# A change to a kernel

A Trainium2 kernel in raw Bass. Each change is traced through the code before it is run; then its result is given, and at the end why.

## The inputs

The reference program's inputs, by name, type and shape:

~~~text
L0_attn_x: float32 [8, 512, 128]
L0_attn_wq: float32 [1024, 128]
L0_attn_wk: float32 [1024, 128]
L0_attn_wv: float32 [1024, 128]
L0_attn_wo: float32 [128, 1024]
L0_ffn_ew: float32 [6, 3]
L0_ffn_act_w: float32 [6]
L0_ffn_We: float32 [20, 128, 128]
L0_ffn_be: float32 [20, 128]
L0_ffn_Wq: float32 [6, 128, 128]
L0_ffn_Wk: float32 [6, 128, 128]
L0_ffn_Wv: float32 [6, 128, 128]
L0_ffn_Wo: float32 [6, 128, 128]
L0_ffn_ln_g: float32 [128]
L0_ffn_ln_b: float32 [128]
~~~

## The kernel

This version passes the check below. Parts that the changes do not touch are left out, as marked.

~~~python
from contextlib import ExitStack
import numpy as np
import concourse.bass as bass
import concourse.mybir as mybir
F32 = mybir.dt.float32
BF16 = mybir.dt.bfloat16
F32R = mybir.dt.float32r
ACT = mybir.ActivationFunctionType
ALU = mybir.AluOpType
AX = mybir.AxisListType
P = 128
B, S, D = 8, 512, 128
CH = S // P
# ... lines 14 to 66 left out
def fold_weights(nc, ew, act_w, We, be, Wq, Wk, Wv, Wo, folded):
# ... lines 68 to 70 left out
    with ExitStack() as ctx:
        def sb(name, shape, dt=F32):
            return ctx.enter_context(nc.sbuf_tensor(name, shape, dt))
        def sem(name):
            return ctx.enter_context(nc.semaphore(name))
# ... lines 76 to 82 left out
        ident = sb("f_ident", [P, P])
# ... lines 84 to 88 left out
        ps_t = [ctx.enter_context(nc.psum_tensor(f"f_pt{i}", [P, 512], F32)) for i in range(2)]
        ps_w = [ctx.enter_context(nc.psum_tensor(f"f_pw{i}", [P, 512], F32)) for i in range(2)]
        ps_b = ctx.enter_context(nc.psum_tensor("f_pb", [P, 512], F32))
# ... lines 92 to 111 left out
        BO = BIAS + 3 * CELLS
# ... lines 113 to 126 left out
        def _(pool):
            pool.memset(ident[:, :], 0.0).then_inc(ident_ready, 1)
            pool.wait_ge(ident_ready, 1)
            pool.affine_select(out=ident[:, :], in_=ident[:, :], compare_op=ALU.not_equal, fill=1.0, base=0,
                               pattern=[[-1, P]], channel_multiplier=1).then_inc(ident_ready, 1)
        @block.tensor
        def _(pe):
            pe.wait_ge(loaded, 16 * LOADS)
            pe.wait_ge(ident_ready, 2)
            pe.transpose(ps_b[:, 0:n_edges], be_rows[:, :], ident[0:n_edges, 0:n_edges]).then_inc(be_turned, 1)
            def weights(c):
                return w_qk[:, 0, c, :], w_qk[:, 1, c, :], w4[:, 2, c, :]
            for c in range(CELLS + 1):
                if c < CELLS:
                    if c >= 2:
                        pe.wait_ge(weT_ready, c - 1)
                    for n, e in enumerate(edges[c]):
                        mm = pe.transpose(ps_t[c % 2][:, n * P:(n + 1) * P], we[:, e, :], ident[:, :])
                    mm.then_inc(we_turned, 1)
                if c >= 1:
# ... lines 147 to 152 left out
                    for n in range(3):
                        mm = pe.matmul(ps_w[b % 2][:, n * P:(n + 1) * P], weT[:, b % 2, n, :], weights(b)[n],
                                       start=True, stop=True)
                    mm.then_inc(products, 1)
            pe.wait_ge(be_ready, 1)
            for c in range(CELLS):
                for n, e in enumerate(edges[c]):
                    at = BIAS + n * CELLS + c
                    mm = pe.matmul(ps_b[:, at:at + 1], weights(c)[n], be_cols[:, e:e + 1], start=True, stop=True)
            mm.then_inc(biases, 1)
            pe.wait_ge(bv_ready, 1)
            pe.wait_ge(qk_bias_ready, 2)
            for c in range(CELLS):
                mm = pe.matmul(ps_b[:, BO + c:BO + c + 1], w4[:, 3, c, :], bv[:, c:c + 1], start=True, stop=True)
            mm.then_inc(bo_product, 1)
        @block.scalar
        def _(act):
            act.wait_ge(loaded, 16 * LOADS)
            for n in range(2):
                for c in range(CELLS):
                    i = act.activation(w_qk[:, n, c, :].rearrange("p (a d h) -> p a d h", a=2, h=4),
                                       w4[:, n, c, :].rearrange("p (a h d) -> p a d h", a=2, h=4), ACT.Copy)
            i.then_inc(reordered, 1)
            for c in range(CELLS):
# ... lines 177 to 179 left out
                act.activation(weT[:, c % 2, :, :], ps_t[c % 2][:, 0:3 * P].rearrange("p (n k) -> p n k", n=3),
                               ACT.Copy).then_inc(weT_ready, 1)
        @block.vector
        def _(dve):
# ... lines 184 to 188 left out
            def scale(c, col, src, by, also=1.0):
                return dve.tensor_scalar(out[:, c, col:col + P], src, by, also, ALU.mult, ALU.mult)
            for c in range(CELLS):
# ... lines 192 to 194 left out
                i = dve.tensor_tensor(out=bq[:, c:c + 1], in0=be_cols[:, e:e + 1], in1=ew_t[:, 3 * c:3 * c + 1],
                                      op=ALU.mult)
# ... lines 197 to 206 left out
            dve.tensor_tensor(out=bv[:, :], in0=bias(2), in1=ew_of[:, 2, :], op=ALU.mult).then_inc(bv_ready, 1)
            dve.tensor_tensor(out=out[:, :, C_QK + 2 * P], in0=bias(1), in1=ew_of[:, 1, :],
                              op=ALU.mult).then_inc(qk_bias_ready, 1)
            dve.scalar_tensor_tensor(out=out[:, :, C_QK + 2 * P + 1], in0=bias(0), scalar=DH ** -0.5,
                                     in1=ew_of[:, 0, :], op0=ALU.mult, op1=ALU.mult).then_inc(qk_bias_ready, 1)
            dve.wait_ge(bo_product, 1)
            dve.tensor_tensor(out=bo[:, :], in0=ps_b[:, BO:BO + CELLS], in1=aw_t[:, :],
                              op=ALU.mult).then_inc(bo_scaled, 1)
# ... lines 215 to 218 left out
def ffn(nc, name, sems, x_in, x_out, ln_g, ln_b, folded, first_group, groups):
# ... lines 220 to 222 left out
    with ExitStack() as ctx:
        def sb(what, shape, dt=F32):
            return ctx.enter_context(nc.sbuf_tensor(f"{name}_{what}", shape, dt))
        def bank(what, dt=F32, n=512):
            return ctx.enter_context(nc.psum_tensor(f"{name}_{what}", [P, n], dt))
        def sem(what):
            return sems(f"ffn_{what}")
        def own_sem(what):
            return ctx.enter_context(nc.semaphore(f"{name}_{what}"))
        nodes = sb("nodes", [P, STREAMS * SLOTS, S])
        queries = [sb(f"queries{p}", [2 * HEAD_ROWS, H // 2, S]) for p in range(2)]
        keys = [sb(f"keys{p}", [2 * HEAD_ROWS, H // 2, S]) for p in range(2)]
        q_parts = [sb(f"q_parts{p}", [P, 2, S], F32R) for p in range(2)]
        k_parts = [sb(f"k_parts{p}", [P, 2, S], F32R) for p in range(2)]
        values = [sb(f"values{p}", [P, CH, H, 2 * DH]) for p in range(2)]
        v_source = [sb(f"v_source{p}", [P, S]) for p in range(2)]
        probs = [sb(f"probs{g}", [P, 4, CH, S]) for g in range(2)]
# ... lines 240 to 242 left out
        mixed = [sb(f"mixed{g}", [P, S]) for g in range(2)]
        inv_sum = sb("inv_sum", [P, 2, CH, 4])
        ctx_tok = sb("ctx_tok", [P, CH, H, DH])
        ctx_feat = sb("ctx_feat", [P, S])
# ... lines 247 to 249 left out
        ident = sb("ident", [P, P])
        zero = sb("zero", [P, S], BF16)
# ... lines 252 to 260 left out
        score_bank = [score_pair[i // 2][:, (i % 2) * S:(i % 2 + 1) * S] for i in range(CH)]
        shifted_bank = [bank(f"shifted{i}") for i in range(2)]
        mix_bank = bank("mix")
        work_bank = bank("work")
# ... lines 265 to 279 left out
        shifted_ready, exp_done = sem("shifted_ready"), sem("exp_done")
# ... lines 281 to 285 left out
        mix_turned, inv_done, ctx_done = sem("mix_turned"), sem("inv_done"), sem("ctx_done")
# ... lines 287 to 334 left out
        def max_events(j, pair):
            if j < 0:
                return max_events(j + H, pair) - MAX_EVENTS
            return 2 * j + j // 2 + (1, 3 if j % 2 else 2)[pair]
# ... lines 339 to 341 left out
        def _(pe):
            pe.wait_ge(consts_ready, 2)
            readers = []
            def claim_work():
                for r in readers:
                    wait(pe, *r)
            def to_work(*last_readers):
                readers[:] = last_readers
            def neg_turn(step, t, j):
# ... lines 351 to 354 left out
                claim_work()
                wait(pe, neg_split, st, tt, 4, u + 1)
                pe.transpose(work_bank[0:16, 0:P],
                             neg_parts[u % 2][:, :, :].rearrange("p n c -> p (n c)").bitcast(F32),
                             ident[:, :]).then_inc(neg_turned, 1)
                to_work((neg_copied, st, tt, 4, u + 1))
            def work(step, t, j, between):
                before, after = step.at(-2), step.at(2)
                tb, ta = (None if t is None else t - 2), (None if t is None else t + 2)
                if j == 0 and runs(t, 0):
                    claim_work()
                    wait(pe, v_source_ready, step, t, 1, 1)
                    wait(pe, wv_loaded[step.par], step, t, 16, 16, Step.half_count)
                    for c in range(CH):
                        mm = pe.matmul(work_bank[:, c * P:(c + 1) * P], v_source[step.par][:, c * P:(c + 1) * P],
                                       w_v[step.par][:, :], start=True, stop=True)
                    mm.then_inc(v_product, 1)
                    to_work((v_ready, step, t, 1, 1))
                if j in (1, 2) and runs(t, -2):
                    claim_work()
                    wait(pe, mixed_ready, before, tb, 2, j)
                    for c in range(CH):
                        mm = pe.transpose(work_bank[:, c * P:(c + 1) * P], mixed[j - 1][:, c * P:(c + 1) * P],
                                          ident[:, :])
                    mm.then_inc(mix_turned, 1)
                    to_work((ctx_done, before, tb, 2, j))
                if j == 3 and runs(t, -2):
                    claim_work()
                    for c in range(CH):
                        mm = pe.transpose(work_bank[:, c * P:(c + 1) * P],
                                          ctx_tok[:, c, :, :].rearrange("p h d -> p (h d)"), ident[:, :])
                    mm.then_inc(ctx_turned, 1)
                    to_work((ctx_ready, before, tb, 1, 1))
                if j == 4 and runs(t, -2):
                    claim_work()
                    wait(pe, wn_loaded[step.par], before, tb, 16, 16, Step.half_count)
                    wn = w_node[step.par]
                    pe.matmul(work_bank[:, :], wn[:, 0:P], nodes[:, before.node(q_slot), :], start=True, stop=False)
                    pe.matmul(work_bank[:, :], wn[:, P:2 * P], ctx_feat[:, :], start=False, stop=True)\
                        .then_inc(node_product, 1)
                    to_work((node_ready, before, tb, 1, 1))
                if j == 5 and runs(t, 2):
                    claim_work()
# ... lines 398 to 400 left out
                    pe.matmul(work_bank[:, :], w_qk[step.par][:, 0:P], nodes[:, after.node(k_slot), :],
                              start=True, stop=True).then_inc(k_product, 1)
                    to_work((k_hi, after, ta, 1, 1), (k_left, after, ta, 1, 1))
                if j == 6 and runs(t, 2):
                    claim_work()
                    wait(pe, node_ready, after, ta, 1, 1 - STREAMS)
                    pe.matmul(work_bank[:, :], w_qk[step.par][:, P:2 * P], nodes[:, after.node(q_slot), :],
                              start=True, stop=True).then_inc(q_product, 1)
                    to_work((q_hi, after, ta, 1, 1), (q_left, after, ta, 1, 1))
            def scores(step, t, j, i):
# ... lines 411 to 417 left out
                rows = slice(HEAD_ROWS * (j // 4), HEAD_ROWS * (j // 4) + SCORE_ROWS)
                mm = pe.matmul(score_bank[i], q[rows, j % 4, i * P:(i + 1) * P].bitcast(F32R),
                               k[rows, j % 4, :].bitcast(F32R), start=True, stop=True)
                if i % 2 or (j % 2 and i == 2):
                    mm.then_inc(scores_ready, 1)
            def shifted(step, t, j, i):
# ... lines 424 to 427 left out
                wait(pe, exp_done, st, tt, 32, 4 * h + i - 1)
# ... lines 429 to 432 left out
                rows = slice(HEAD_ROWS * (h // 4), HEAD_ROWS * (h // 4) + SHIFT_ROWS)
                pe.matmul(shifted_bank[i % 2][:, :], k[rows, h % 4, i * P:(i + 1) * P].bitcast(F32R),
                          q[rows, h % 4, :].bitcast(F32R), start=True, stop=True).then_inc(shifted_ready, 1)
            def mix(step, t, j):
# ... lines 437 to 443 left out
                wait(pe, exp_done, st, tt, 32, 16 * g + 12 + c + 1)
                for h in range(4):
                    mm = pe.matmul(mix_bank[32 * h:32 * h + 32, :], values[st.par][:, c, 4 * g + h, :],
                                   probs[g][:, h, c, :], start=(c == 0), stop=(c == CH - 1))
                mm.then_inc(mix_done, 1)
# ... lines 449 to 460 left out
            def inputs(group):
                for s in range(STREAMS):
                    pe.wait_ge(in_normed, half_norm(group * STREAMS + s))
                    for c in range(CH):
                        mm = pe.transpose(score_bank[s][:, c * P:(c + 1) * P], tokens[s][:, c, :], ident[:, :])
                    mm.then_inc(in_turned, 1)
# ... lines 467 to 476 left out
            for n in range(2 * STREAMS):
# ... lines 478 to 480 left out
                for c in range(CH):
                    cols = slice(c * P, (c + 1) * P)
                    src = tokens[s][:, c, :] if group == 0 else nodes[:, s * SLOTS + OUT_SLOT, cols]
                    mm = pe.transpose(score_bank[s][:, cols], src, ident[:, :])
                mm.then_inc(out_turned, 1)
        @block.scalar
        def _(act):
            def exp(step, t, j, i):
# ... lines 489 to 496 left out
                act.activation(probs[g][:, h % 4, i, :], shifted_bank[i % 2][:, :], ACT.Exp).then_inc(exp_done, 1)
            def mixed_out(step, t, j):
# ... lines 499 to 506 left out
                act.activation(mixed[g][:, :], mix_bank[:, :], ACT.Copy).then_inc(mixed_ready, 1)
            def neg_copy(step, t, j):
# ... lines 509 to 514 left out
                act.activation(neg_rows[u % 2][:, :], work_bank[0:16, 0:P], ACT.Copy).then_inc(neg_copied, 1)
            def work(step, t, j):
                before, after = step.at(-2), step.at(2)
                tb, ta = (None if t is None else t - 2), (None if t is None else t + 2)
                if j == 0 and runs(t, 0):
                    wait(act, v_product, step, t, 1, 1)
                    wait(act, mix_done, step, t, 8, -8)
                    act.activation(values[step.par][:, :, :, 0:DH],
                                   work_bank[:, :].rearrange("p (c h d) -> p c h d", c=CH, h=H),
                                   ACT.Copy).then_inc(v_ready, 1)
                if j == 3 and runs(t, -2):
                    wait(act, ctx_turned, before, tb, 1, 1)
                    wait(act, node_product, before, tb, 1, 0)
                    act.activation(ctx_feat[:, :], work_bank[:, :], ACT.Copy).then_inc(ctx_ready, 1)
                if j == 4 and runs(t, -2):
                    wait(act, node_product, before, tb, 1, 1)
                    act.activation(nodes[:, before.node(out_slot), :], work_bank[:, :], ACT.Identity,
                                   bias=w_node[step.par][:, 2 * P:2 * P + 1]).then_inc(node_ready, 1)
                for jj, product, parts, hi, col in ((5, k_product, k_parts, k_hi, 2 * P),
                                                    (6, q_product, q_parts, q_hi, 2 * P + 1)):
                    if j == jj and runs(t, 2):
# ... lines 536 to 538 left out
                        act.activation(parts[step.par][:, 0, :], work_bank[:, :], ACT.Identity,
# ... lines 540 to 556 left out
            def inputs(group):
                spreads(group * STREAMS, 0)
                for s in range(STREAMS):
                    act.wait_ge(in_turned, half_norm(group * STREAMS + s))
                    dst = nodes[:, s * SLOTS, :] if group == 0 else tokens[s][:, :, :].rearrange("p c n -> p (c n)")
                    act.activation(dst, score_bank[s], ACT.Copy).then_inc(in_ready, 1)
# ... lines 563 to 568 left out
        def _(dve):
            def maxima(step, t, j):
                if not runs(t, 0):
                    return
                for p in range(2):
# ... lines 574 to 578 left out
                    for n in range(parts):
                        dve.wait_ge(scores_ready, step.count(MAX_EVENTS, max_events(j, p) - (parts - 1 - n)))
                        width = 2 // parts
                        dve.tensor_reduce(neg_max[u % 2][:, col + n:col + n + width],
                                          score_pair[p][:, n * S:(n + width) * S].rearrange("p (c k) -> p c k", c=width),
                                          AX.X, ALU.max, negate=True).then_inc(max_done, 1)
            def work(step, t, j):
                before, after = step.at(-2), step.at(2)
                tb, ta = (None if t is None else t - 2), (None if t is None else t + 2)
                if j in (1, 2) and runs(t, -2):
                    g = j - 1
                    turned = work_bank[:, :].rearrange("p (c h n) -> p c h n", c=CH, h=4)
                    wait(dve, mix_turned, before, tb, 2, g + 1)
                    dve.reciprocal(inv_sum[:, g, :, :], turned[:, :, :, DH]).then_inc(inv_done, 1)
                    wait(dve, inv_done, before, tb, 2, g + 1)
                    wait(dve, ctx_turned, before, tb, 1, 0)
                    dve.tensor_tensor(out=ctx_tok[:, :, 4 * g:4 * g + 4, :], in0=turned[:, :, :, 0:DH],
                                      in1=inv_sum[:, g, :, :].unsqueeze(3).broadcast_to([P, CH, 4, DH]),
                                      op=ALU.mult).then_inc(ctx_done, 1)
                for jj, parts, hi, left, col in ((5, k_parts, k_hi, k_left, 2 * P),
                                                 (6, q_parts, q_hi, q_left, 2 * P + 1)):
                    if j == jj and runs(t, 2):
                        wait(dve, hi, after, ta, 1, 1)
                        dve.scalar_tensor_tensor(out=parts[step.par][:, 1, :], in0=work_bank[:, :],
# ... lines 603 to 623 left out
            def inputs(group):
# ... lines 625 to 628 left out
                for s in range(STREAMS):
                    n = group * STREAMS + s
                    dve.wait_ge(spread_done, norm(n))
                    dve.reciprocal(inv_spread[:, s, :], spread[:, s, :]).then_inc(inv_spread_done, 1)
                    dve.wait_ge(inv_spread_done, norm(n))
                    for c in range(CH):
                        i = dve.tensor_scalar(tokens[s][:, c, :], tokens[s][:, c, :], moments[:, s, c, 0:1],
                                              inv_spread[:, s, c:c + 1], ALU.subtract, ALU.mult)
                    i.then_inc(in_normed, 1)
            def second_inputs():
# ... lines 639 to 642 left out
                dve.tensor_scalar(gain[:, :], gain[:, :], 0.5, None, ALU.mult)
                dve.tensor_scalar(offset[:, :], offset[:, :], 0.5, None, ALU.mult).then_inc(halves_ready, 1)
# ... lines 645 to 647 left out
            for group in range(2):
# ... lines 649 to 652 left out
                for s in range(STREAMS):
                    n = group * STREAMS + s
                    dve.wait_ge(spread_done, norm(2 * STREAMS + n))
                    dve.reciprocal(inv_spread[:, s, :], spread[:, s, :]).then_inc(inv_spread_done, 1)
                    if group == 1:
                        dve.wait_ge(out_summed, half_norm(s))
                    for c in range(CH):
                        i = dve.scalar_tensor_tensor(out=tokens[s][:, c, :],
                                                     in0=score_bank[s][:, c * P:(c + 1) * P],
                                                     scalar=moments[:, s, c, 0:1], in1=gain[:, :],
                                                     op0=ALU.subtract, op1=ALU.mult)
# ... lines 664 to 668 left out
                    for c in range(CH):
                        cols = slice(c * P, (c + 1) * P)
                        i = dve.scalar_tensor_tensor(out=res[:, cols], in0=tokens[s][:, c, :],
                                                     scalar=inv_spread[:, s, c:c + 1], in1=res[:, cols],
                                                     op0=ALU.mult, op1=ALU.add)
                    i.then_inc(out_summed, 1)
        @block.gpsimd
        def _(pool):
# ... lines 677 to 715 left out
            pool.memset(ident[:, :], 0.0).then_inc(ident_zeroed, 1)
            pool.wait_ge(ident_zeroed, 1)
            pool.affine_select(out=ident[:, :], in_=ident[:, :], compare_op=ALU.not_equal, fill=1.0, base=0,
# ... lines 719 to 721 left out
            for n in range(2 * STREAMS):
# ... lines 723 to 727 left out
                pool.tensor_tensor(out=res, in0=res, in1=offset[:, :].unsqueeze(1).broadcast_to([P, CH, P]),
                                   op=ALU.add).then_inc(res_offset, 1)
        @block.sync
        def _(sp):
# ... lines 732 to 743 left out
            def place_qk(step, t, j):
# ... lines 745 to 748 left out
                par, rows = nxt.par, slice(HEAD_ROWS * half, HEAD_ROWS * (half + 1))
# ... lines 750 to 797 left out
AH, AD = 16, 64
PAIRS = AH // 2
ROPE_THETA = 10000.0
TILES = AH * AD // P
MASKED = -1e30
SCORE_LOADS = (((0, 0), (2, P)), ((1, 0),), ((3, 0),))
P_AT = (0, P, 3 * P, 6 * P)
TURN_LOADS = (((0, 0),), ((1, 0), (3, 3 * P)), ((2, 0),))
TURN_WIDTH = (S, S, 2 * P)
PT_AT = {0: 0, 1: S, 3: S + 3 * P, 2: 2 * S}
P_COLS = 10 * P
def rope_tables():
    inv = (1.0 / np.float32(ROPE_THETA) ** (np.arange(0, AD, 2, dtype=np.float32) / np.float32(AD))).astype(np.float32)
    angle = np.outer(inv, np.arange(S, dtype=np.float32)).astype(np.float32)
    cos, sin = np.cos(angle).astype(np.float32), np.sin(angle).astype(np.float32)
    return np.concatenate([cos] * 4), np.concatenate([-sin, sin] * 2)
def attention(nc, x_in, x_out, wq, wk, wv, wo, cos, sin, batches):
    with ExitStack() as ctx:
        def sb(what, shape, dt=F32):
            return ctx.enter_context(nc.sbuf_tensor(f"a_{what}", shape, dt))
        def bank(what):
            return ctx.enter_context(nc.psum_tensor(f"a_{what}", [P, 512], F32))
        def sem(what):
            return ctx.enter_context(nc.semaphore(f"a_{what}"))
        raw_w = [sb(f"raw_w{n}", [P, TILES, P]) for n in range(4)]
        w_q, w_k, w_v, w_o = turned_w = [sb(f"w_{n}", [P, TILES, P]) for n in "qkvo"]
        cos_k, sin_k, cos_q, sin_q = (sb(n, [P, S]) for n in ("cos_k", "sin_k", "cos_q", "sin_q"))
        ident = sb("ident", [P, P])
        ident_h = sb("ident_h", [P, P], BF16)
        causal = sb("causal", [P, P], BF16)
        eps = sb("eps", [P, 1])
        zero = sb("zero", [P, S], BF16)
        tokens = sb("tokens", [P, batches, CH, P])
        stats = sb("stats", [P, batches, CH, 6])
        moments = sb("moments", [P, batches, CH, 2])
        spread = sb("spread", [P, batches, CH])
        inv_spread = sb("inv_spread", [P, batches, CH])
        x_all = sb("x_all", [P, batches, S])
        x_now = sb("x_now", [P, S])
        q_raw, k_raw, q_swap, k_swap, q_cos, k_cos = (
            sb(n, [P, S]) for n in ("q_raw", "k_raw", "q_swap", "k_swap", "q_cos", "k_cos"))
        q_rot = [[sb(f"q_rot{p}{a}", [P, S]) for a in range(2)] for p in range(2)]
        k_rot = [sb(f"k_rot{p}", [P, S]) for p in range(2)]
# ... lines 841 to 847 stand in the diff
        result = sb("result", [P, CH, P])
        score_bank = [bank(f"score{i}") for i in range(3)]
        turn_bank = [bank(f"turn{i}") for i in range(2)]
        ctx_bank, out_bank, work_bank = bank("ctx"), bank("out"), bank("work")
        loaded, consts = sem("loaded"), sem("consts")
        zeros_ready, tables_ready = sem("zeros_ready"), sem("tables_ready")
        ident_zeroed, causal_zeroed = sem("ident_zeroed"), sem("causal_zeroed")
        w_turned, w_ready = sem("w_turned"), sem("w_ready")
        tok_loaded = [sem(f"tok_loaded{half}") for half in range(2)]
        stats_done, moments_done, spread_done = sem("stats_done"), sem("moments_done"), sem("spread_done")
        inv_spread_done, normed, turned_in, x_all_ready = (
            sem("inv_spread_done"), sem("normed"), sem("turned_in"), sem("x_all_ready"))
        x_now_ready = sem("x_now_ready")
        product, work_out = sem("product"), sem("work_out")
# ... lines 862 to 868 stand in the diff
        block = ctx.enter_context(nc.Block())
        LOADS = 6
        CONSTS = 3
        def pair(b, n, per=1, extra=0):
            return b * (PAIRS * per) + (n * per + extra)
        def head(b, n, a, per=1, extra=0):
            return b * (2 * PAIRS * per) + ((2 * n + a) * per + extra)
        def first_batch(b):
            return isinstance(b, int) and b == 0
        def stages(engine, stage):
            stage(0, 0, before=False)
            with engine.Fori(0, batches - 1) as b:
                for n in range(1, PAIRS + 1):
                    stage(b, n)
            for n in range(1, PAIRS - 1):
                stage(batches - 1, n)
            stage(batches - 1, PAIRS - 1, ahead=False)
            stage(batches - 1, PAIRS, this=False, ahead=False)
        halves = (slice(0, batches // 2), slice(batches // 2, batches))
        @block.sync
        def _(sp):
            x_src = x_in.rearrange("b (c p) d -> p b c d", p=P)
            x_dst = x_out.rearrange("b (c p) d -> p b c d", p=P)
            for half, part in enumerate(halves):
                sp.dma_start(tokens[:, part, :, :].rearrange("p b c d -> p (b c) d"),
                             x_in[part, :, :].rearrange("b (c p) d -> p (b c) d", p=P)).then_inc(tok_loaded[half], 16)
            for n, w in enumerate((wq, wk, wv)):
                sp.dma_start(raw_w[n][:, :, :], w.rearrange("(t p) d -> p t d", p=P)).then_inc(loaded, 16)
            sp.dma_start(raw_w[3][:, :, :], wo.rearrange("d (t p) -> d t p", p=P)).then_inc(loaded, 16)
            sp.dma_start(cos_k[:, :], cos).then_inc(loaded, 16)
            sp.dma_start(sin_k[:, :], sin).then_inc(loaded, 16)
            def swap(job_pair, in_loop):
                for which, (dst, src) in enumerate(((q_swap, q_raw), (k_swap, k_raw))):
                    wait_apart(sp, (loaded, 16 * LOADS), work_out, job_pair(3, which + 1))
                    if in_loop:
                        wait_apart(sp, (loaded, 16 * LOADS), q_ready if which == 0 else k_ready, job_pair(1, 0))
# ... lines 905 to 908 left out
            def stage(b, n, this=True, ahead=True, before=True):
                if ahead:
                    swap(lambda per, extra: pair(b, n + 1, per, extra), True)
                if n == PAIRS:
                    wait_apart(sp, (loaded, 16 * LOADS), summed, b + 2)
                    sp.dma_start(x_dst[:, b, :, :], result[:, :, :]).then_inc(stored, 16)
                    wait_apart(sp, (loaded, 16 * LOADS), stored, b * 16 + 16)
                    if this:
# ... lines 917 to 919 left out
        def _(pool):
            pool.memset(zero[:, :], 0.0)
            pool.memset(ident[:, :], 0.0).then_inc(ident_zeroed, 1)
            pool.wait_ge(ident_zeroed, 1)
            pool.affine_select(out=ident[:, :], in_=ident[:, :], compare_op=ALU.not_equal, fill=1.0, base=0,
                               pattern=[[-1, P]], channel_multiplier=1).then_inc(ident_zeroed, 1)
            pool.wait_ge(ident_zeroed, 2)
            pool.tensor_copy(ident_h[:, :], ident[:, :]).then_inc(consts, 1)
# ... lines 928 to 931 left out
            def sin_parts(job_pair):
                for which, (tile, table) in enumerate(((q_swap, sin_q), (k_swap, sin_k))):
                    pool.wait_ge(swapped[which], job_pair(64, 64))
                    pool.tensor_tensor(out=tile[:, :], in0=tile[:, :], in1=table[:, :], op=ALU.mult)\
# ... lines 936 to 946 left out
            def stage(b, n, this=True, ahead=True, before=True):
                if ahead:
                    if n == PAIRS - 1:
                        take_batch(b + 1, pair(b, PAIRS, 3, 0))
                    sin_parts(lambda per, extra: pair(b, n + 1, per, extra))
            stages(pool, stage)
        @block.tensor
        def _(pe):
            pe.wait_ge(consts, CONSTS)
            pe.wait_ge(loaded, 16 * LOADS)
            for w in range(4):
                for half in range(2):
# ... lines 959 to 961 left out
                    for t in range(4):
                        mm = pe.transpose(turn_bank[half][:, t * P:(t + 1) * P], raw_w[w][:, 4 * half + t, :],
                                          ident[:, :])
                    mm.then_inc(w_turned, 1)
            def inputs(part):
                for b in range(part.start, part.stop):
                    pe.wait_ge(normed, b + 1)
                    if b >= 3:
                        pe.wait_ge(x_all_ready, b - 2)
                    for c in range(CH):
                        mm = pe.transpose(score_bank[b % 3][:, c * P:(c + 1) * P], tokens[:, b, c, :], ident[:, :])
                    mm.then_inc(turned_in, 1)
            def claim_work(value):
                if value is not None:
                    pe.wait_ge(work_out, value)
            def project(w, n, free):
                claim_work(free)
                pe.matmul(work_bank[:, :], w[:, n, :], x_now[:, :], start=True, stop=True).then_inc(product, 1)
            def project_v(n, free):
                claim_work(free)
                for c in range(CH):
                    mm = pe.matmul(work_bank[:, c * P:(c + 1) * P], x_now[:, c * P:(c + 1) * P], w_v[:, n, :],
                                   start=True, stop=True)
                mm.then_inc(product, 1)
            def scores(b, n, a, banks):
                first = n == 0 and a == 0 and first_batch(b)
                par = n % 2
                if a == 0 and 0 in banks:
                    pe.wait_ge(q_ready, pair(b, n, 1, 1))
                    pe.wait_ge(k_ready, pair(b, n, 1, 1))
                for bank_n in banks:
                    load = SCORE_LOADS[bank_n]
                    if not first:
                        pe.wait_ge(exp_done, head(b, n, a, 3, bank_n + 1 - 3))
                    for i, col in load:
                        out = score_bank[bank_n][:, col:col + (i + 1) * P]
                        pe.matmul(out, q_rot[par][a][:, i * P:(i + 1) * P], k_rot[par][:, 0:(i + 1) * P],
                                  start=True, stop=True, skip_group_check=True)
                        mm = pe.matmul(out[:, i * P:(i + 1) * P], ident_h[:, :], causal[:, :],
                                       start=False, stop=True, skip_group_check=True)
                    mm.then_inc(scores_ready, 1)
            def turn(b, n, a, loads):
# ... lines 1004 to 1010 stand in the diff
                        pe.wait_ge(turn_out_act, head(b, n, a, 2, 0))
                    if x == 2:
                        pe.wait_ge(turn_out_dve, head(b, n, a, 1, 1))
                    for j, col in load:
                        for i in range(j, CH):
                            at = col + (i - j) * P
# ... lines 1017 to 1022 stand in the diff
                for j in range(CH):
                    for a in range(2):
                        mm = pe.matmul(ctx_bank[AD * a:AD * a + AD, j * P:], v_tok[n % 2][:, j, AD * a:AD * a + AD],
                                       probs_t[a][:, PT_AT[j]:PT_AT[j] + (CH - j) * P],
                                       start=(j == 0), stop=(j == CH - 1), skip_group_check=True)
                mm.then_inc(mixed, 1)
            def project_out(b, n):
                pe.wait_ge(ctx_out, pair(b, n, 1, 1))
                if n == 0:
                    pe.wait_ge(summed, b + 1)
                for c in range(CH):
                    mm = pe.matmul(out_bank[:, c * P:(c + 1) * P], ctx_t[:, c * P:(c + 1) * P], w_o[:, n, :],
                                   start=(n == 0 and c == 0), stop=(n == PAIRS - 1), skip_group_check=True)
                mm.then_inc(projected, 1)
            inputs(halves[0])
            pe.wait_ge(w_ready, 8)
            pe.wait_ge(x_now_ready, 1)
            project(w_q, 0, None)
            project(w_k, 0, 1)
            project_v(0, 2)
            inputs(halves[1])
            pe.wait_ge(x_all_ready, batches)
            pe.wait_ge(zeros_ready, 1)
            def stage(b, n, this=True, ahead=True, before=True):
                nxt = (n + 1) % PAIRS
                if ahead:
                    if n == PAIRS - 1:
                        pe.wait_ge(x_now_ready, b + 2)
                    project(w_q, nxt, pair(b, n + 1, 3, 0))
                if this:
                    scores(b, n, 0, (0, 1, 2))
                if ahead:
                    project(w_k, nxt, pair(b, n + 1, 3, 1))
                if before:
                    turn(b, n - 1, 1, (0, 1))
                if this:
                    scores(b, n, 1, (0, 1))
                if before:
                    turn(b, n - 1, 1, (2,))
# ... lines 1062 to 1071 stand in the diff
                if before:
                    project_out(b, n - 1)
            stages(pe, stage)
        @block.scalar
        def _(act):
            act.wait_ge(consts, CONSTS)
            for half, part in enumerate(halves):
                act.wait_ge(moments_done, half + 1)
                act.activation(spread[:, part, :], moments[:, part, :, 1], ACT.Sqrt, bias=eps[:, 0:1])\
                    .then_inc(spread_done, 1)
                for k in range(4 * half, 4 * half + 4):
                    act.wait_ge(w_turned, k + 1)
                    act.activation(turned_w[k // 2][:, k % 2 * 4:k % 2 * 4 + 4, :],
                                   turn_bank[k % 2][:, :].rearrange("p (t o) -> p t o", t=4), ACT.Copy)\
                        .then_inc(w_ready, 1)
            def inputs(part):
                for b in range(part.start, part.stop):
                    act.wait_ge(turned_in, b + 1)
                    act.activation(x_all[:, b, :], score_bank[b % 3][:, :], ACT.Copy).then_inc(x_all_ready, 1)
            def take(dst, job_pair, which, also=()):
                act.wait_ge(product, job_pair(3, which + 1))
                for s_, value in also:
                    act.wait_ge(s_, value)
                act.activation(dst, work_bank[:, :] if which < 2 else
                               work_bank[:, :].rearrange("p (c o) -> p c o", c=CH), ACT.Copy).then_inc(work_out, 1)
# ... lines 1097 to 1102 stand in the diff
                        last = act.activation(probs[a][:, P_AT[i]:P_AT[i] + (i + 1) * P],
                                              score_bank[bank_n][:, col:col + (i + 1) * P], ACT.Exp,
                                              bias=neg_max[a][:, i:i + 1], accum_out=sums[a][:, i:i + 1])
                    last.then_inc(exp_done, 1)
            def turn_out(b, n, a, x):
                act.wait_ge(turned, head(b, n, a, 3, x + 1))
                at = (0, S, 2 * S)[x]
                act.activation(probs_t[a][:, at:at + TURN_WIDTH[x]], turn_bank[(a + x) % 2][:, 0:TURN_WIDTH[x]],
                               ACT.Copy).then_inc(turn_out_act, 1)
            first = lambda per, extra: extra
            inputs(halves[0])
            take(q_raw[:, :], first, 0)
            take(k_raw[:, :], first, 1)
            take(v_tok[0][:, :, :], first, 2)
            inputs(halves[1])
            def stage(b, n, this=True, ahead=True, before=True):
                def job(per, extra):
                    return pair(b, n + 1, per, extra)
                if ahead:
                    take(q_raw[:, :], job, 0, ((swapped[0], job(64, 0)), (cos_done, job(2, -1))))
                if this:
                    exps(b, n, 0)
                if ahead:
                    take(k_raw[:, :], job, 1, ((swapped[1], job(64, 0)), (cos_done, job(2, 0))))
                if before:
                    turn_out(b, n - 1, 1, 1)
                    turn_out(b, n - 1, 1, 2)
# ... lines 1130 to 1137 stand in the diff
                    take(v_tok[(n + 1) % 2][:, :, :], job, 2)
                if this:
                    turn_out(b, n, 0, 2)
            stages(act, stage)
# ... lines 1142 to 1148 stand in the diff
                    for c in range(CH):
                        last = dve.bn_stats(stats[:, b, c, :], tokens[:, b, c, :])
                last.then_inc(stats_done, 1)
                dve.wait_ge(stats_done, half + 1)
                for b in range(part.start, part.stop):
                    for c in range(CH):
                        last = dve.bn_aggr(moments[:, b, c, :], stats[:, b, c, :])
                last.then_inc(moments_done, 1)
            for half, part in enumerate(halves):
                dve.wait_ge(spread_done, half + 1)
                dve.reciprocal(inv_spread[:, part, :], spread[:, part, :]).then_inc(inv_spread_done, 1)
                dve.wait_ge(inv_spread_done, half + 1)
                for b in range(part.start, part.stop):
                    for c in range(CH):
                        last = dve.tensor_scalar(tokens[:, b, c, :], tokens[:, b, c, :], moments[:, b, c, 0:1],
                                                 inv_spread[:, b, c:c + 1], ALU.subtract, ALU.mult)
                    last.then_inc(normed, 1)
            for p in range(2):
                for a in range(2):
                    i = dve.memset(q_rot[p][a][AD * (1 - a):AD * (1 - a) + AD, :], 0.0)
            i.then_inc(zeros_ready, 1)
            dve.wait_ge(loaded, 16 * LOADS)
            dve.tensor_scalar(cos_q[:, :], cos_k[:, :], AD ** -0.5, None, ALU.mult).then_inc(tables_ready, 1)
            dve.tensor_scalar(sin_q[:, :], sin_k[:, :], AD ** -0.5, None, ALU.mult).then_inc(tables_ready, 1)
            dve.wait_ge(tables_ready, 2)
            def cos_parts(job_pair):
                for which, (dst, src, table) in enumerate(((q_cos, q_raw, cos_q), (k_cos, k_raw, cos_k))):
                    dve.wait_ge(work_out, job_pair(3, which + 1))
                    dve.tensor_tensor(out=dst[:, :], in0=src[:, :], in1=table[:, :], op=ALU.mult)\
                        .then_inc(cos_done, 1)
            def rotate(par, job_pair):
                dve.wait_ge(cos_done, job_pair(2, 2))
                dve.wait_ge(sin_done, job_pair(2, 1))
                for a in range(2):
                    rows = slice(AD * a, AD * a + AD)
                    i = dve.tensor_tensor(out=q_rot[par][a][rows, :], in0=q_cos[rows, :], in1=q_swap[rows, :],
                                          op=ALU.add)
                i.then_inc(q_ready, 1)
                dve.wait_ge(sin_done, job_pair(2, 2))
                dve.tensor_tensor(out=k_rot[par][:, :], in0=k_cos[:, :], in1=k_swap[:, :], op=ALU.add)\
                    .then_inc(k_ready, 1)
            def maxima(b, n, a):
                for bank_n, load in enumerate(SCORE_LOADS):
                    dve.wait_ge(scores_ready, head(b, n, a, 3, bank_n + 1))
                    for i, col in load:
                        last = dve.tensor_reduce(neg_max[a][:, i:i + 1],
# ... lines 1195 to 1209 stand in the diff
            first = lambda per, extra: extra
            cos_parts(first)
            rotate(0, first)
            def stage(b, n, this=True, ahead=True, before=True):
                def job(per, extra):
                    return pair(b, n + 1, per, extra)
                if this:
                    maxima(b, n, 0)
# ... lines 1218 to 1234 stand in the diff
                    dve.tensor_tensor(out=result[:, :, :], in0=out_bank[:, :].rearrange("p (c d) -> p c d", c=CH),
                                      in1=result[:, :, :], op=ALU.add).then_inc(summed, 1)
            stages(dve, stage)
def macaron_kernel(nc, x, wq, wk, wv, wo, ew, act_w, We, be, Wq, Wk, Wv, Wo, ln_g, ln_b, cos, sin, out):
    folded = nc.dram_tensor("folded_weights", [CELLS, P, C_END], F32).ap()
    x1 = nc.dram_tensor("x_after_first_ffn", [B, S, D], F32).ap()
    x2 = nc.dram_tensor("x_after_attention", [B, S, D], F32).ap()
    stack = ExitStack()
    shared = {}
    def sems(name):
        if name not in shared:
            shared[name] = stack.enter_context(nc.semaphore(name))
        return shared[name]
    with stack:
        layers(nc, sems, x, wq, wk, wv, wo, ew, act_w, We, be, Wq, Wk, Wv, Wo, ln_g, ln_b, cos, sin, folded, x1, x2,
               out)
def layers(nc, sems, x, wq, wk, wv, wo, ew, act_w, We, be, Wq, Wk, Wv, Wo, ln_g, ln_b, cos, sin, folded, x1, x2, out):
    groups = B // STREAMS
    fold_weights(nc, ew, act_w, We, be, Wq, Wk, Wv, Wo, folded)
    ffn(nc, "ffn1", sems, x, x1, ln_g, ln_b, folded, 0, groups)
    attention(nc, x1, x2, wq, wk, wv, wo, cos, sin, B)
    ffn(nc, "ffn2", sems, x2, out, ln_g, ln_b, folded, groups, groups)
_INS = ["L0_attn_x", "L0_attn_wq", "L0_attn_wk", "L0_attn_wv", "L0_attn_wo", "L0_ffn_ew", "L0_ffn_act_w", "L0_ffn_We",
        "L0_ffn_be", "L0_ffn_Wq", "L0_ffn_Wk", "L0_ffn_Wv", "L0_ffn_Wo", "L0_ffn_ln_g", "L0_ffn_ln_b"]
def kernel(**inputs):
    import numpy as _np
    import concourse.bacc as _bacc
    from concourse import mybir as _mybir
    from concourse.bass_utils import run_bass_kernel_spmd as _run
    nc = _bacc.Bacc("TRN2", target_bir_lowering=False, num_devices=1)
    arrays, args = {}, []
    given = {name: _np.ascontiguousarray(inputs[name]) for name in _INS}
    given["rope_cos"], given["rope_sin"] = rope_tables()
    for name, a in given.items():
        arrays[f"in_{name}"] = a
        args.append(nc.dram_tensor(f"in_{name}", a.shape, _mybir.dt.from_np(a.dtype), kind="ExternalInput").ap())
    args.append(nc.dram_tensor("out_0", (B, S, D), F32, kind="ExternalOutput").ap())
# ... lines 1272 to 1274 left out
~~~

## The check

Each version is built for the chip and then run in the instruction-level simulator with its race detector on. The run must end, and the outputs must be finite and agree with the reference within bounds. A version can fail by a data race, a semaphore race, a deadlock, NaN or inf, wrong values, a read of memory that it has not written, or a refusal by the build. The simulator fills memory that was never written with NaN and refuses most reads of bytes that still belong to an earlier tile. The race detector takes semaphore waits and drains, with what follows from them, as order. Queue order serves between TensorE's matmuls and transposes, except in the row-tile case below; on another engine it does not order a compute instruction's write after an earlier compute instruction's read, whatever the distance. It also counts as data races, when nothing orders them, two engines on one PSUM bank and 32-partition quadrant, reads included; two matmuls from different row tiles of one tiling mode into one bank and quadrant; and two Pool instructions in which different Q7 cores both read or both write the same 16 partitions, the cores being counted from each operand's start partition. A wait on an engine's compute instruction covers its earlier compute instructions. Most reads of SBUF or PSUM bytes last written under another tensor's name are refused, padding included.

## Change 1, to the kernel above

~~~diff
--- before.py
+++ after.py
@@ -841,7 +841,8 @@
         v_tok = [sb(f"v_tok{p}", [P, CH, P]) for p in range(2)]
         neg_max = [sb(f"neg_max{a}", [P, CH]) for a in range(2)]
         sums = [sb(f"sums{a}", [P, CH]) for a in range(2)]
-        inv_sums = [sb(f"inv_sums{a}", [P, CH]) for a in range(2)]
+        inv_sums = [sb(f"inv_sums{p}", [P, 2, CH]) for p in range(2)]
+        inv_rows = sb("inv_rows", [P, S])
         probs = [sb(f"probs{a}", [P, P_COLS]) for a in range(2)]
         probs_t = [sb(f"probs_t{a}", [P, P_COLS]) for a in range(2)]
         ctx_t = sb("ctx_t", [P, S])
@@ -862,7 +863,7 @@
         swapped = [sem(n) for n in ("q_swapped", "k_swapped")]
         cos_done, sin_done, q_ready, k_ready = sem("cos_done"), sem("sin_done"), sem("q_ready"), sem("k_ready")
         scores_ready, max_done, exp_done = sem("scores_ready"), sem("max_done"), sem("exp_done")
-        inv_done, probs_ready = sem("inv_done"), sem("probs_ready")
+        inv_done, inv_turned, inv_out = sem("inv_done"), sem("inv_turned"), sem("inv_out")
         turned, turn_out_dve, turn_out_act = sem("turned"), sem("turn_out_dve"), sem("turn_out_act")
         mixed, ctx_out, projected = sem("mixed"), sem("ctx_out"), sem("projected")
         x_loaded, summed, stored = sem("x_loaded"), sem("summed"), sem("stored")
@@ -1004,7 +1005,7 @@
                 for x in loads:
                     load = TURN_LOADS[x]
                     if x == 0:
-                        pe.wait_ge(probs_ready, head(b, n, a, 1, 1))
+                        pe.wait_ge(exp_done, head(b, n, a, 3, 3))
                     if x == 0 and not (n == 0 and a == 0 and first_batch(b)):
                         pe.wait_ge(turn_out_act, head(b, n, a, 2, -1))
                     if x == 1 and not (n == 0 and a == 0 and first_batch(b)):
@@ -1017,6 +1018,15 @@
                             mm = pe.transpose(turn_bank[(a + x) % 2][:, at:at + P],
                                               probs[a][:, P_AT[i] + j * P:P_AT[i] + (j + 1) * P], ident[:, :])
                     mm.then_inc(turned, 1)
+            def turn_inverse(b, n, free):
+                claim_work(free)
+                pe.wait_ge(inv_done, head(b, n, 1, 1, 1))
+                for c in range(CH):
+                    for a in range(2):
+                        mm = pe.matmul(work_bank[AD * a:AD * a + AD, c * P:(c + 1) * P],
+                                       inv_sums[n % 2][:, a, c:c + 1].broadcast_to([P, AD]), ident[:, :],
+                                       start=True, stop=True)
+                mm.then_inc(inv_turned, 1)
             def mix(b, n):
                 pe.wait_ge(turn_out_dve, pair(b, n, 2, 2))
                 pe.wait_ge(turn_out_act, pair(b, n, 4, 4))
@@ -1062,10 +1072,13 @@
                 if this:
                     scores(b, n, 1, (2,))
                 if before:
+                    turn_inverse(b, n - 1, pair(b, n + 1, 3, 2) if ahead else pair(b, n, 3, 3))
                     mix(b, n - 1)
                 if this:
                     turn(b, n, 0, (0, 1))
                 if ahead:
+                    if before:
+                        pe.wait_ge(inv_out, pair(b, n, 1, 0))
                     project_v(nxt, pair(b, n + 1, 3, 2))
                 if this:
                     turn(b, n, 0, (2,))
@@ -1097,6 +1110,7 @@
             def exps(b, n, a):
                 if not (n == 0 and first_batch(b)):
                     act.wait_ge(turned, head(b, n, a, 3, -3))
+                    act.wait_ge(inv_done, head(b, n, a, 1, -1))
                 for bank_n, load in enumerate(SCORE_LOADS):
                     act.wait_ge(max_done, head(b, n, a, 3, bank_n + 1))
                     for i, col in load:
@@ -1130,8 +1144,8 @@
                 if this:
                     exps(b, n, 1)
                 if before:
-                    act.wait_ge(mixed, pair(b, n, 1, 0))
-                    act.activation(ctx_t[:, :], ctx_bank[:, :], ACT.Copy).then_inc(ctx_out, 1)
+                    act.wait_ge(inv_turned, pair(b, n, 1, 0))
+                    act.activation(inv_rows[:, :], work_bank[:, :], ACT.Copy).then_inc(inv_out, 1)
                 if this:
                     turn_out(b, n, 0, 1)
                 if ahead:
@@ -1142,7 +1156,7 @@
         @block.vector
         def _(dve):
             dve.memset(eps[:, :], LN_EPS_BLOCK).then_inc(consts, 1)
-            dve.memset(inv_sums[0][:, :], 0.0).then_inc(summed, 1)
+            dve.memset(inv_sums[0][:, :, :], 0.0).then_inc(summed, 1)
             for half, part in enumerate(halves):
                 dve.wait_ge(tok_loaded[half], 16)
                 for b in range(part.start, part.stop):
@@ -1195,15 +1209,14 @@
                                                  score_bank[bank_n][:, col:col + (i + 1) * P], AX.X,
                                                  ALU.max, negate=True)
                     last.then_inc(max_done, 1)
-            def normalise(b, n, a):
+            def invert(b, n, a):
                 dve.wait_ge(exp_done, head(b, n, a, 3, 3))
-                dve.reciprocal(inv_sums[a][:, :], sums[a][:, :]).then_inc(inv_done, 1)
-                dve.wait_ge(inv_done, head(b, n, a, 1, 1))
-                for i in range(CH):
-                    cols = slice(P_AT[i], P_AT[i] + (i + 1) * P)
-                    last = dve.tensor_scalar(probs[a][:, cols], probs[a][:, cols], inv_sums[a][:, i:i + 1], None,
-                                             ALU.mult)
-                last.then_inc(probs_ready, 1)
+                dve.reciprocal(inv_sums[n % 2][:, a, :], sums[a][:, :]).then_inc(inv_done, 1)
+            def normalise(b, n):
+                dve.wait_ge(inv_out, pair(b, n, 1, 1))
+                dve.wait_ge(mixed, pair(b, n, 1, 1))
+                dve.tensor_tensor(out=ctx_t[:, :], in0=ctx_bank[:, :], in1=inv_rows[:, :], op=ALU.mult)\
+                    .then_inc(ctx_out, 1)
             def turn_out(b, n, a):
                 dve.wait_ge(turned, head(b, n, a, 3, 1))
                 dve.tensor_copy(probs_t[a][:, 0:S], turn_bank[a % 2][:, :]).then_inc(turn_out_dve, 1)
@@ -1218,17 +1231,19 @@
                 if before:
                     turn_out(b, n - 1, 1)
                 if this:
-                    normalise(b, n, 0)
+                    invert(b, n, 0)
                 if ahead:
                     cos_parts(job)
                 if this:
                     maxima(b, n, 1)
+                if before:
+                    normalise(b, n - 1)
                 if this:
                     turn_out(b, n, 0)
                 if ahead:
                     rotate((n + 1) % 2, job)
                 if this:
-                    normalise(b, n, 1)
+                    invert(b, n, 1)
                 if n == PAIRS:
                     dve.wait_ge(projected, pair(b, PAIRS, 1, 0))
                     dve.wait_ge(x_loaded, b * 16 + 16)
~~~

### Trace

1. The hunks in diff order.
- Buffers: `inv_sums` becomes two [P, 2, CH] tiles indexed by pair parity; `inv_rows` [P, S] is new, 2048 bytes per partition.
- Semaphores: `probs_ready` goes; `inv_turned` and `inv_out` come.
- PE `turn`: the wait at x == 0 becomes `exp_done` >= head(b, n, a, 3, 3).
- PE `turn_inverse(b, n, free)`: new; waits on `work_out` and `inv_done`, writes `work_bank`, increments `inv_turned`.
- PE `stage`: calls `turn_inverse` before `mix`; `project_v` gains an `inv_out` wait.
- ACT `exps`: adds an `inv_done` wait.
- ACT `stage`: the `ctx_bank` to `ctx_t` copy becomes `work_bank` to `inv_rows`.
- DVE: the memset covers 3-D `inv_sums[0]`; `invert` replaces the old normalise; the new `normalise(b, n)` multiplies `ctx_bank` by `inv_rows` into `ctx_t`.
- DVE `stage`: `invert` at both places, `normalise(b, n - 1)` after the second maxima.

2. Operands of `turn_inverse`. The stationary operand is [P, AD] with step 0, dim 0 still being the partition; the moving one is `ident`, 128 fp32 columns. For a = 0 and 1 the output starts at partition 0 and 64, 64 partitions each, the same shape as in `mix`. K is 128, so both use all rows and no two row tiles meet. Each output row is sum_k inv[k] * ident[k, col] = inv[col], the reciprocal for token c*128+col, repeated over 64 feature rows. That fits `ctx_bank`, laid out as feature by token. Every matmul is a complete group with `start=True`; as the Trainium skill's PSUM page says, `start` clears written bits and leaves data, so earlier columns survive. The DVE product has one PSUM input, `ctx_bank`, and one SBUF input. Legal.

3. Are written bytes there before each read? `inv_sums[n % 2][:, a, :]` is written by `invert(b, n, a)`. `turn_inverse` waits for `inv_done` >= head(b, n, 1, 1, 1): pair 0 needs 2, reached by the inverts for a = 0 and a = 1. Pair 9 (b=1, n=1) needs 16 + 3 + 1 = 20, and ten pairs give 20. `inv_rows` is written by ACT and read after `inv_out` >= pair(b, n, 1, 1). Each buffer has its writer.

4. Reuse of `inv_sums` parity. `invert` of pair k overwrites what the inverse of pair k-2 read. It waits for `exp_done` of pair k; ACT reaches those exps after its `inv_turned` wait in the stage before, which covers pair k-2. The completed PE reads precede the overwrite.

5. `sums` and `probs`. The removed `inv_done` self-wait guarded the scaling, which is gone with it. ACT rewrites `sums[a]` in `exps`: `act.wait_ge(inv_done, head(b, n, a, 1, -1))`. For pair 1, a = 0, that is 1, the invert of (0, 0); for a = 1 it is 2, the invert of (0, 1). Closed. `probs` now has ACT as writer, with PE reading after `exp_done` three for that head, and ACT rewriting after `turned`. DVE no longer touches it.

6. `work_bank` in an ordinary stage, b=0, n=1. PE issues q of job 2 after `work_out` >= 6, k after 7, then `turn_inverse` with free = pair(0, 2, 3, 2) = 8. Job 2's `take` of k is the eighth increment, so the bank is free. ACT then waits `inv_turned` >= 1 and reads. Could `project_v` overwrite that read? `pe.wait_ge(inv_out, pair(b, n, 1, 0))` is 1, met on that read's completion. Its own claim of 8 still holds because inverse reads do not increment `work_out`. Closed.

7. `inv_rows`, `ctx_bank` and `ctx_t` reuse. ACT's next write to `inv_rows` follows its waits for `max_done` of the second head, and DVE runs those maxima after the previous `normalise`. In the last stage there are no exps, but ACT waits `inv_turned`, whose PE instruction follows `pe.wait_ge(ctx_out, ...)` in the previous `project_out`. The same `ctx_out` wait protects `ctx_bank` from the next `mix`. DVE rewrites `ctx_t` after `mixed`, which comes after the previous `project_out` on the in-order matmul queue.

8. Is there a cycle inside a stage? DVE `normalise(n-1)` stands after `maxima(b, n, 1)`, so ACT can finish `exps(b, n, 1)`, which precedes its inverse copy. `mix(n-1)` needs DVE's and ACT's turn-outs of n-1, both issued earlier in the stage. The q and k takes need `cos_done` and `swapped` of the preceding job. No cycle appears in middle stages.

9. Stages without `ahead`. Free is then `pair(b, n, 3, 3)`, which is 24b + 3n + 3. At b=7, n=7 it is 168 + 21 + 3 = 192. The available increments of `work_out` come from `take` alone, three per job. The jobs are 0 from the prologue, 1 from stage(0, 0), 2 to 57 from the loop over b = 0..6 and n = 1..8, and 58 to 63 from stage(7, 1..6). That is 64 jobs and 192 increments. The n=7 claim is just met.

10. The last call is `stage(batches - 1, PAIRS, this=False, ahead=False)`, with `before` still True. It runs `turn_inverse(7, 7, pair(7, 8, 3, 3))`. The value is 7*24 + 8*3 + 3 = 195. `claim_work` tests for None alone and issues `pe.wait_ge(work_out, 195)`. Can anything add three more? `take` of q and k sit under `if ahead:`, the v take likewise, and the new ACT copy increments `inv_out`. The count stays at 192. PE stops there; ACT then waits for `inv_turned` >= 64 with 63 given, DVE for `inv_out` >= 64, and SP for the last `summed`.

11. Remaining places. `mix` and `project_out` of pair 63 sit behind the blocked wait, so the last batch is never stored. Space: growth is about 2.1 KiB per partition. One semaphore is added net; the total is not printed.

12. Weighing. The races tested close on printed waits, and the arithmetic is sound for every pair up to 62. The claim of 195 against 192 increments is certain on every schedule, and it is met in the final stage of `attention`. The forecast is a hang there.

Verdict before the run: it deadlocks (chance of passing: 3 in 100).

### Result

The version deadlocked.

~~~text
DeadlockException: Deadlock detected!
simulate(): machine quiescent with 6 timeline(s) still parked — deadlock:
  The program has branches, so an instruction said to be still to come may never run.
  Core 0: PE is stuck at I-12084 (EventSemaphore, just before kernel.py:1026): a_work_out (Sem201) is 192 and must be >= 195. Everything found on this core that adds to it has run; ACT I-12945 (Activation, kernel.py:1108) is the last in program order.
  Core 0: PL is stuck at I-13873 (EventSemaphore, just before kernel.py:715): barrier_Pool_Activation_PE_DVE_SP_gather (Sem96) is 0 and must be >= 4. SP I-13870 (Drain, just before kernel.py:783) would add 1, but comes 3 instructions after I-10226, where SP is stuck; 7 more instructions would add to it.
  Core 0: DVE is stuck at I-13854 (EventSemaphore, just before kernel.py:1218): a_inv_out (Sem213) is 63 and must be >= 64. ACT I-12981 (Activation, kernel.py:1148) would add 1, but ACT is stuck at it.
  Core 0: ACT is stuck at I-12981 (Activation, kernel.py:1148): a_inv_turned (Sem212) is 63 and must be >= 64. PE I-12092 (Matmult, kernel.py:1026) would add 1, but comes 8 instructions after I-12084, where PE is stuck.
  Core 0: SP is stuck at I-10226 (DMACopy, kernel.py:915): a_summed (Sem221) is 8 and must be >= 9. DVE I-13858 (TensorTensor, kernel.py:1250) would add 1, but comes 3 instructions after I-13854, where DVE is stuck.
~~~

## Trying a fix

Step 10 found it: PE stops before kernel.py:1026 because `a_work_out` is 192 and the last stage's free value is 195. ACT at 63 of 64 on `a_inv_turned`, DVE and SP follow from that. The repair must claim the 192 copies that exist.

~~~diff
--- before.py
+++ after.py
@@ -1073,5 +1073,5 @@
                     scores(b, n, 1, (2,))
                 if before:
-                    turn_inverse(b, n - 1, pair(b, n + 1, 3, 2) if ahead else pair(b, n, 3, 3))
+                    turn_inverse(b, n - 1, pair(b, n + 1, 3, 2) if ahead else pair(b, n, 3, 3 if this else 0))
                     mix(b, n - 1)
                 if this:
~~~

`this` is False only in the last call, where the claim becomes 168 + 24 = 192, already reached; the stage before keeps 192. The previous inverse in `work_bank` has been read by then, since `project_out` waited for `ctx_out` 63, which follows `inv_out` 63. No wait or buffer is added. The remaining risk is a race or value error that the hang hid; the printed waits show none. Chance of passing: 90 in 100.

The patched version passed the check.

The run confirms that the claim of 192 is met and that the hang hid no second fault that the check reports; a chip run was not made. The patch cures the fault: `turn_inverse` still waits for the last `take` from `work_bank`, and its matmuls for pair 63 are now issued. It changes a threshold in the last call alone, so no overlap and no part of the change is given up.

## Why change 1 failed

A wait above the total of all increments never ends; the code's count and the message show it here. Before the change, `work_bank` was claimed in the stages only by the projections, all under `if ahead:`, so the last call claimed nothing. The Trainium skill's page on debugging hangs lists unsatisfiable semaphore waits as a cause, so a chip would hang too (not run).

The trace in hindsight. The forecast of a hang was right. Step 10 decided it, on the count made in step 9.

Step 8 is false in "both issued earlier in the stage": only the turn-outs of head a = 1 are. Those of a = 0 were issued in the stage before, so its conclusion stands.

Step 11 is false in "about 2.1 KiB": 2048 bytes for `inv_rows` plus 32 for `inv_sums` are 2080 bytes, or 2.03 KiB.

Step 11 left the semaphore total open because lines are left out; the program was built and ran, which settles it and the space. That the patched version passes supports the closures in steps 2 to 8 in the simulator only.

To carry over. When a change adds a semaphore claim to a stage function called with flags, evaluate its threshold in every call, the peeled ones with their flags, and compare it with the increments that can be made before that wait ends.
